# A change to a kernel

A Trainium2 kernel in raw Bass. Each change is traced through the code before it is run; then its result is given, and at the end why.

## The inputs

From the reference program:

~~~python
kernel_name = 'mk_recurrent_d2_jaxref_r4_41cfc6'
~~~

The reference program's inputs, by name, type and shape:

~~~text
L0_attn_x: float32 [4, 1024, 256]
L0_attn_qkv_w: float32 [256, 768]
L0_attn_qkv_b: float32 [768]
L0_attn_proj_w: float32 [256, 256]
L0_attn_proj_b: float32 [256]
L0_attn_rel_bias: float32 [127, 16]
L0_ffn_w_router: float32 [256, 32]
L0_ffn_w_gate: float32 [32, 256, 256]
L0_ffn_w_up: float32 [32, 256, 256]
L0_ffn_w_down: float32 [32, 256, 256]
L1_attn_Wq: float32 [256, 256]
L1_attn_bq: float32 [256]
L1_attn_Wk: float32 [256, 256]
L1_attn_bk: float32 [256]
L1_attn_Wv: float32 [256, 256]
L1_attn_bv: float32 [256]
L1_ffn_Wg: float32 [256, 8]
L1_ffn_bg: float32 [8]
L1_ffn_W1: float32 [8, 256, 1024]
L1_ffn_b1: float32 [8, 1024]
L1_ffn_W2: float32 [8, 1024, 256]
L1_ffn_b2: float32 [8, 256]
~~~

## The kernel

This version passes the check below. Parts that the changes do not touch are left out, as marked.

~~~python
import numpy as np
import concourse.bass as bass
from concourse import mybir
F32 = mybir.dt.float32
I32 = mybir.dt.int32
ALU = mybir.AluOpType
ACT = mybir.ActivationFunctionType
AX = mybir.AxisListType
P = 128
BATCH, SEQ, D = 4, 1024, 256
T = BATCH * SEQ
NT = T // P
KD = D // P
LN_EPS = 1e-5
HEADS, WIN = 16, 64
HD = D // HEADS
PAIRS = HEADS // 2
E0, F0 = 32, 256
CAP = -(-5 * T // (4 * E0))
SLOTS0 = E0 * CAP
E1, F1, TOPK = 8, 1024, 2
PAIR_SLOTS, SINGLE_SLOTS, PAIRS_BEFORE = T * TOPK // (2 * P), E1, 18
SLOT_TILES = [2] * PAIRS_BEFORE + [1] * SINGLE_SLOTS + [2] * (PAIR_SLOTS - PAIRS_BEFORE)
SLOT_AT = [*range(0, 2 * PAIRS_BEFORE, 2), *range(2 * PAIR_SLOTS, 2 * PAIR_SLOTS + SINGLE_SLOTS),
           *range(2 * PAIRS_BEFORE, 2 * PAIR_SLOTS, 2)]
NSLOT = len(SLOT_TILES)
TILES1 = sum(SLOT_TILES)
SLOTS1 = TILES1 * P
assert PAIRS_BEFORE % 2 == 0 and (T * TOPK + E1 * (P - 1)) // P <= TILES1
KF1, WEXP = F1 // P, KD * F1 + F1 // P * D + F1 // P + D
UNIT_EPS, TOPK_EPS = 1e-8, 1e-8
CONST_COLS = {}
def constants():
    p = np.arange(P)
    parts = [
# ... lines 36 to 40 left out
        ("iota0", np.tile(np.arange(E0), (P, 1))),
        ("iota0_low", np.tile(np.arange(E0) - E0, (P, 1))),
        ("iota1_low", np.tile(np.arange(E1) - E1, (P, 1))),
        ("token", (np.arange(NT) * P)[None, :] + p[:, None] + 1),
        ("row_no", np.tile(np.arange(P), (P, 1))),
        ("row_aside", T + 1 + np.arange(TILES1)[None, :] % 2 * P + p[:, None]),
        ("slot_start", np.tile(np.array(SLOT_AT) * P, (P, 1))),
    ]
    at = 0
# ... lines 50 to 63 left out
CONSTS = constants()
class Waits:
    def __init__(self, engine):
        self.engine, self.seen = engine, {}
    def wait_ge(self, sem, value):
        if self.seen.get(sem, 0) < value:
            self.engine.wait_ge(sem, value)
            self.seen[sem] = value
class Count:
    def __init__(self):
        self.n = 0
    def step(self):
        self.n += 1
        return 1
class Use:
    def __init__(self, bank, before, filled, emptied):
        self.bank, self.before, self.filled, self.emptied = bank, before, filled, emptied
class Banks:
    def __init__(self):
        self.fills, self.frees, self.use = [0] * 8, [0] * 8, {}
    def take(self, item, bank, frees=1):
        before = self.frees[bank]
        self.fills[bank] += 1
        self.frees[bank] += frees
        self.use[item] = Use(bank, before, self.fills[bank], self.frees[bank])
GT = 4 * CAP // P
GROUP = 4
UNITS, UW, UT, SR, PR0, STEPS = NT // 2, 4, 2 * P, 2, 3, 2 * NT
FIRST_TILES = 7
RR, TILES0, ROWS_AT_ONCE = 4, SLOTS0 // P, 8
FIRST_EXPERT_STEP = 8
POOL_STEPS = [*range(9), *range(50, STEPS)]
QUARTERS = NT // 4
def schedule0(banks):
    plan, turns = [], {"misc": 0, "gu": 0}
    def bank_of(kind):
        turns[kind] += 1
        return {"misc": (2, 3), "gu": (4, 5)}[kind][turns[kind] % 2]
    def add(what, *at):
        item = (what, *at)
        plan.append(item)
        if what in ("q", "v", "pturn", "oturn", "proj", "rows", "down"):
            banks.take(item, bank_of("misc"))
        elif what == "k":
            banks.take(item, bank_of("misc"), 2)
        elif what == "gu":
            banks.take(item, bank_of("gu"))
        elif what == "score":
            banks.take(item, at[0] % 2)
        elif what == "pv":
            banks.take((*item, 0), 6)
            banks.take((*item, 1), 7)
        elif what == "turn":
            layer, g = at
            for t in range(g, g + 8, 2):
                banks.take(("turn", layer, t // 2), (4, 5)[(t // 2) % 2])
        elif what == "logits0" and at[0] in (8, 24):
            banks.take(("logits0", at[0] // 16), 6 + at[0] // 16)
        elif what == "route0_count":
            for i in range(2):
                banks.take(("before0", i), 4 + i)
                banks.take(("total0", i), 6 + i)
        elif what == "route0_sum":
            banks.take(item, 4)
        elif what == "fold":
            for n in range(3):
                for c in range(KD):
                    banks.take(("wf", n, c), c)
            banks.take(("bf",), 2)
        elif what == "route1":
            banks.take(item, 4)
    def routing():
        for what in ("best", "hot", "count", "put", "rows", "sum", "known", "get", "gate"):
            add(f"route0_{what}")
            yield
# ... lines 139 to 191 left out
    def advance(generator, n=1):
        return [next(generator, generator) for _ in range(n)][-1] is generator
    route, ffn, combine = routing(), experts(), combination()
    def turned(g):
        add("turn", 0, g)
        add("logits0", g)
# ... lines 198 to 230 left out
    for _ in combine:
        pass
    return plan
CH = 2 * P
CHUNKS, PER_BATCH = T // CH, SEQ // CH
QQ, KK, VV = 0, 1, 2
HR, FIRST_H_BANK = 3, 2
WR = 3
XR = 3
YR = 6
ROW_GROUPS = [(k, t) for t in range(0, NT, ROWS_AT_ONCE) for k in range(TOPK)]
DX = D + E1
XS_AT = PAIRS_BEFORE + SINGLE_SLOTS
IN_ORDER = NSLOT - 8
PASS_AT_ONCE = 2
STORE_AT = IN_ORDER + QUARTERS // PASS_AT_ONCE + 1
FR, SR1, PR1 = 6, 3, 3
NO_ROW = 2 * T
def schedule1(banks):
    plan, turns = [], {"spectra": 0}
    def add(what, *at):
        item = (what, *at)
        plan.append(item)
        if what == "spectra":
            for n in (KK, VV, QQ):
                turns["spectra"] += 1
                banks.take(("spectra", at[0], n), turns["spectra"] % 2)
        elif what == "nyq_count":
            banks.take(("nyq_upto",), 2)
            banks.take(("nyq_total",), 3)
        elif what == "route1_count":
            banks.take(("before1",), 4)
            banks.take(("total1",), 5)
        elif what == "nyq_turn":
            banks.take(item, 6)
        elif what in ("rows_of", "inverse"):
            banks.take(item, 7)
        elif what == "xg_turn":
            banks.take(item, 6)
        elif what == "w1":
            if at[0] == 0:
                for c in range(HR):
                    banks.take((*item, c), FIRST_H_BANK + c)
        elif what == "w2":
            banks.take(item, 5)
# ... lines 276 to 286 left out
    for n in range(WR):
        add("load_weights", n)
    add("rows_of")
    for n in range(2):
        add("load_rows1", n)
    add("nyq_turn")
    add("spectra", 2)
    add("bind", 0)
    add("magnitudes", 1)
    add("route1_rest")
    add("xg_turn", 0)
    unstored = list(range(IN_ORDER, NSLOT))
    for n in range(NSLOT):
        ch = n + 1
        if n + 2 < NSLOT:
            add("load_rows1", n + 2)
        if n >= IN_ORDER:
            for q in range(QUARTERS)[PASS_AT_ONCE * (n - IN_ORDER):][:PASS_AT_ONCE]:
                add("load_pass", q)
        add("w1", n)
        if n + 1 < NSLOT:
            add("xg_turn", n + 1)
        passing = range(QUARTERS)[PASS_AT_ONCE * (n - 1 - IN_ORDER):][:PASS_AT_ONCE] if n > IN_ORDER else ()
        if n > IN_ORDER:
            add("final", n - 1)
        for q in passing:
            add("pass", q)
        if ch + 2 < CHUNKS:
            add("spectra", ch + 2)
        if ch < CHUNKS:
# ... lines 317 to 319 left out
            add("magnitudes", ch + 1)
        if ch - 1 < CHUNKS:
            add("inverse", ch - 1)
        for q in passing:
            add("store_pass", q)
        add("y1_out", n)
        if IN_ORDER <= n + 1 < NSLOT:
            add("load_sums", n + 1)
        if n + WR < NSLOT:
            add("load_weights", n + WR)
        if XS_AT <= n < XS_AT + QUARTERS:
            add("load_xs", n - XS_AT)
        if n >= STORE_AT:
            for _ in range(2):
                add("store_final", unstored.pop(0))
    for n in unstored[:-1]:
        add("store_final", n)
    add("final", NSLOT - 1)
    add("store_final", NSLOT - 1)
    add("last")
    return plan
def build(nc, a, out):
    top, SBUF_END = [16512], 229344
    def place(name, shape, dtype=F32):
        size = 4
        for n in shape[1:]:
            size *= n
        t = nc.alloc_sbuf_tensor_at(name, list(shape), dtype, offset=top[0])
        top[0] += -(-size // 32) * 32
        assert top[0] <= SBUF_END, (name, top[0])
        return t
    def dram(name, shape):
        return nc.dram_tensor(name, shape, F32, kind="Internal").ap()
    signal = nc.alloc_semaphore
    PS = nc.alloc_psum_tensor("PS", [P, 8, 512], F32)
# ... lines 355 to 359 left out
    free = [signal(f"bank{b}_free") for b in range(8)]
    xn0_dram, result0 = dram("xn0_dram", (T, D)), dram("result0", (SLOTS0, D))
    xn0_view = xn0_dram.rearrange("(t p) d -> p t d", p=P)
    xn_dram, sums = dram("xn_dram", (T, DX)), dram("sums", (T + 2 * P, D))
    wf_dram = dram("wf_dram", (P, 3 * KD * (D + 1)))
    xs_dram = dram("xs_dram", (T, 2 * D))
    x_view = a["x"].rearrange("(t p) d -> p t d", p=P)
    xs_view = xs_dram.rearrange("(t p) (h d) -> p h t d", p=P, h=2)
    x1_view = xs_view[:, 0, :, :]
    xn_view = xn_dram.rearrange("(t p) d -> p t d", p=P)
    out_view = out.rearrange("(t p) d -> p t d", p=P)
    sums_view = sums[0:T, :].rearrange("(t p) d -> p t d", p=P)
    const = place("const", [P, CONSTS[0].shape[1]])
    C = {n: const[:, lo:hi] for n, (lo, hi) in CONST_COLS.items()}
    ident = C["ident"]
# ... lines 375 to 377 left out
    token_of = place("token_of", [P, TILES1], I32)
    sum_to = place("sum_to", [P, TILES1], I32)
# ... lines 380 to 385 left out
    NB = D + 1
    RN = E1 + 3
# ... lines 388 to 394 left out
    X = place("X", [P, NT, D])
    xn_base = top[0]
    XN = place("XN", [P, NT, D])
    after_xn = top[0]
    XT = place("XT", [P, NT // 2, KD, 2 * P])
    s_base = top[0]
    S = place("S", [P, NT, D])
# ... lines 402 to 429 left out
    KB = place("KB", [P, KD, UW, 4, WIN])
    VW = 2 * HD + 1
    VB = place("VB", [P, 2, 2, PAIRS, 2, VW])
# ... lines 433 to 436 left out
    PT = place("PT", [P, 2, KD, 4, P])
    after_pt = top[0]
    inv_sum = place("inv_sum", [P, KD, 4, 2])
    O = place("O", [P, 2, PAIRS, HD])
    OT = place("OT", [P, 2, P])
# ... lines 442 to 487 left out
    slot_f = place("slot_f", [P, TOPK, NT])
    slot1 = place("slot1", [P, TOPK, NT], I32)
    weight1 = place("weight1", [P, TOPK, NT])
    number1 = place("number1", [P, TOPK, NT])
    turn_of = tmp1[:, 0:2 * TOPK * NT // E1, :].rearrange("p (a k n) e -> p a k (n e)", a=2, k=TOPK)
    weight_of = place("weight_of", [P, 2, NT, E1])
    tile_i = place("tile_i", [P, TOPK, NT], I32)
    tile_f = place("tile_f", [P, TOPK, NT])
    in_tile = place("in_tile", [P, TOPK, NT])
# ... lines 497 to 501 left out
    row_token = place("row_token", [P, TILES1])
# ... lines 503 to 515 left out
    Z = place("Z", [P, 3, 3, 2, CH])
    SQ = place("SQ", [P, 2, 3, 2, CH])
    MAG = place("MAG", [P, 3, 3, CH])
    PR = place("PR", [P, 2, 4, CH])
    RUN = place("RUN", [P, 2, 2, CH])
    U = place("U", [P, 2, 2, CH])
    s1 = place("s1", [P, 2, 2, D])
    KF = KF1
    top[0] = persistent_top
    WE = place("WE", [P, WR, WEXP])
# ... lines 526 to 528 left out
    b1 = [WE[:, i, KD * F1 + KF * D:KD * F1 + KF * D + KF] for i in range(WR)]
    b2 = [WE[:, i, WEXP - D:WEXP] for i in range(WR)]
    top[0] = persistent_top + -(-4 * WR * WEXP // 32) * 32
    xg = place("xg", [P, XR, 2, DX])
    xgT = place("xgT", [P, 2, KD, 2 * P])
    chosen = place("chosen", [P, NSLOT, E1])
    part_w = place("part_w", [P, 2, 2, E1])
    slot_w = place("slot_w", [P, 2, 2])
    assert top[0] <= after_xn
    top[0] = s_base
    hT = place("hT", [P, 2, KF, 2 * P])
    y1 = place("y1", [P, YR, 2, D])
    so_far = place("so_far", [P, 2, 2, D])
    assert top[0] <= work
    top[0] = after_xn
    xs = [place(f"xs{q}", [P, 2, 4, D]) for q in range(QUARTERS // 2)]
    assert top[0] <= s_base
    top[0] = work
    xs += [place(f"xs{q}", [P, 2, 4, D]) for q in range(QUARTERS // 2, QUARTERS)]
    sums_of = place("sums_of", [P, PR1, 4, D])
    gate_of = place("gate_of", [P, 4, D])
    xs_of = place("xs_of", [P, SR1, 2, 2 * D])
    fin = place("fin", [P, FR, 2, D])
    const_in = signal("const_in")
    x_in = [signal(f"x{q}_in") for q in range(QUARTERS)]
# ... lines 554 to 560 left out
    route, count_ready, reset_ready = signal("route"), signal("count_ready"), signal("reset_ready")
# ... lines 562 to 579 left out
    x1_saved, xn_saved = signal("x1_saved"), signal("xn_saved")
    def wait_layer0_end(w):
        u = use["proj", NT - 1]
        w.wait_ge(free[u.bank], u.emptied)
        for i in range(2):
            w.wait_ge(y0_out[i], 16 * E0)
# ... lines 586 to 589 left out
    centered1, exp1_ready, hot1_ready, slot1_ready = signal("centered1"), signal("exp1_ready"), signal("hot1_ready"), signal("slot1_ready")
# ... lines 591 to 595 left out
    rows_cut, hot_tile_found, hot_tile_ready = signal("rows_cut"), signal("hot_tile_found"), signal("hot_tile_ready")
    hot_row_ready, hot_used = signal("hot_row_ready"), signal("hot_used")
    row_step, rows_ready, number_step = signal("row_step"), signal("rows_ready"), signal("number_step")
    we_in = [signal(f"weights{i}_in") for i in range(WR)]
    xg_in = [signal(f"xg{i}_in") for i in range(XR)]
    y1_out = signal("y1_out")
    sums_zeroed, weights_saved = signal("sums_zeroed"), signal("weights_saved")
    weight_step, chosen_ready, slot_w_step, y_biased, y_summed = (signal("weight_step"), signal("chosen_ready"),
                                                                  signal("slot_w_step"), signal("y_biased"), signal("y_summed"))
    so_far_in = [signal(f"so_far{i}_in") for i in range(2)]
    gated_pass, gate_step, pass_ready, pass_stored = (signal("gated_pass"), signal("gate_step"), signal("pass_ready"),
                                                      signal("pass_stored"))
    xs_of_in = [signal(f"xs_of{i}_in") for i in range(SR1)]
    gated_fin, fin_step, fin_ready = signal("gated_fin"), signal("fin_step"), signal("fin_ready")
    stored = [signal(f"stored{i}") for i in range(2)]
    def wait_x_free(w):
        w.wait_ge(x1_saved, 16 * QUARTERS)
        w.wait_ge(xn_saved, 16 * (NT // 8))
        last = use["turn", 1, NT // 2 - 1]
        w.wait_ge(full[last.bank], last.filled)
    def wait_rows_known(w):
        w.wait_ge(rows_ready, 3)
        w.wait_ge(weights_saved, 16)
        w.wait_ge(chosen_ready, 1)
    def wait_attn1_end(w):
        for i in range(2):
            w.wait_ge(s1_saved[i], 16 * (CHUNKS // 2))
        w.wait_ge(ran, 2 * CHUNKS)
        w.wait_ge(summed, 2 * CHUNKS)
    def wait_sums(w, n):
        w.wait_ge(y1_out, 16 * sum(SLOT_TILES[:n + 1]))
    def tensor(e):
        w = Waits(e)
        def fill_from(u):
            w.wait_ge(free[u.bank], u.before)
        def emptied(item):
            w.wait_ge(free[use[item].bank], use[item].emptied)
        def turn(layer, g):
            w.wait_ge(const_in, 16)
            for pair in range(g // 2, g // 2 + 4):
                u = use["turn", layer, pair]
                fill_from(u)
                out_v = PS[:, u.bank, :].rearrange("p (k n) -> p k n", k=KD)
                for k in range(KD):
                    for j in range(2):
                        w.wait_ge(ln_xn, NT * layer + 2 * pair + j + 1)
                        m = e.transpose(out_v[:, k, j * P:(j + 1) * P], XN[:, 2 * pair + j, k * P:(k + 1) * P], ident)
                m.then_inc(full[u.bank], 1)
# ... lines 644 to 819 left out
        for what, *at in plan1:
# ... lines 821 to 875 left out
            elif what == "xg_turn":
# ... lines 877 to 880 left out
                out_v = PS[:, u.bank, :].rearrange("p (k n) -> p k n", k=KD)
                for j in range(SLOT_TILES[n]):
                    for k in range(KD):
                        m = e.transpose(out_v[:, k, j * P:(j + 1) * P], xg[:, n % XR, j, k * P:(k + 1) * P], ident)
                m.then_inc(full[u.bank], 1)
            elif what == "w1":
                n, = at
# ... lines 888 to 910 left out
    def vector(e):
        w = Waits(e)
        step, nyq_n, inv_n, bind_n = Count(), Count(), Count(), Count()
        def filled_by(u):
            w.wait_ge(full[u.bank], u.filled)
# ... lines 916 to 941 left out
        def over_experts(v, n_e):
            return v.unsqueeze(2).to_broadcast([P, NT, n_e])
        def over_tiles(v, n_e):
            return v.unsqueeze(1).to_broadcast([P, NT, n_e])
        def routed():
            w.wait_ge(route, step.n)
        def first_best(scores, best, iota_low, n_e, tmp, hot, first):
            routed()
            e.tensor_tensor(tmp, scores, over_experts(best, n_e), ALU.is_equal).then_inc(route, step.step())
            routed()
            e.scalar_tensor_tensor(out=tmp, in0=tmp, scalar=-float(n_e), in1=over_tiles(iota_low, n_e), op0=ALU.mult,
                                   op1=ALU.add).then_inc(route, step.step())
            routed()
            e.tensor_reduce(first, tmp, AX.X, ALU.min).then_inc(route, step.step())
            routed()
            e.tensor_scalar(first, first, float(n_e), None, ALU.add).then_inc(route, step.step())
            routed()
            return e.tensor_tensor(hot, over_tiles(iota_low, n_e), over_experts(first, n_e), ALU.is_equal)
        def make_reset(reset):
            e.memset(reset, 1.0).then_inc(route, step.step())
            routed()
            e.memset(reset[:, :, 0:1], 0.0).then_inc(reset_ready, 1)
# ... lines 964 to 986 left out
        for what, *at in plan0:
# ... lines 988 to 1151 left out
            elif what == "proj":
                t, = at
                u = use["proj", t]
                filled_by(u)
                w.wait_ge(sums_zeroed, 16)
                if t >= FIRST_TILES:
                    w.wait_ge(gate_ready, 1)
                    w.wait_ge(rows0_known, 1)
# ... lines 1160 to 1199 left out
        def nyq_done():
            w.wait_ge(nyq_step, nyq_n.n)
        def inv_done():
            w.wait_ge(inv_step, inv_n.n)
        for what, *at in plan1:
# ... lines 1205 to 1274 left out
            elif what == "route1_slots":
# ... lines 1276 to 1319 left out
                    e.tensor_reduce(slot_f[:, k, :], tmp1[:, :, :], AX.X, ALU.add).then_inc(route, step.step())
                routed()
                e.tensor_copy(slot1[:, :, :], slot_f[:, :, :]).then_inc(slot1_ready, 1)
                for i, (least, shift) in enumerate(((PAIRS_BEFORE * 2 * P, SINGLE_SLOTS * P),
                                                    (PAIR_SLOTS * 2 * P, -(PAIR_SLOTS - PAIRS_BEFORE) * 2 * P - SINGLE_SLOTS * P))):
                    e.tensor_scalar(turn_of[:, i, :, :], slot_f[:, :, :], float(least), float(shift), ALU.is_ge,
                                    ALU.mult).then_inc(number_step, 1)
                w.wait_ge(number_step, 2)
                e.tensor_tensor(turn_of[:, 0, :, :], turn_of[:, 0, :, :], turn_of[:, 1, :, :], ALU.add).then_inc(number_step, 1)
                w.wait_ge(number_step, 3)
                e.tensor_tensor(turn_of[:, 0, :, :], turn_of[:, 0, :, :], slot_f[:, :, :], ALU.add).then_inc(number_step, 1)
                w.wait_ge(number_step, 4)
                for k in range(TOPK):
                    e.tensor_tensor(number1[:, k, :], turn_of[:, 0, k, :], turn_of[:, 0, 1 - k, :], ALU.is_gt).then_inc(
                        number_step, 1)
                w.wait_ge(slot1_ready, 1)
                e.tensor_scalar(tile_i[:, :, :], slot1[:, :, :], P.bit_length() - 1, None, ALU.logical_shift_right).then_inc(
                    route, step.step())
                routed()
                e.tensor_copy(tile_f[:, :, :], tile_i[:, :, :]).then_inc(route, step.step())
                routed()
                e.scalar_tensor_tensor(out=in_tile[:, :, :], in0=tile_f[:, :, :], scalar=-float(P), in1=slot_f[:, :, :],
                                       op0=ALU.mult, op1=ALU.add).then_inc(rows_cut, 1)
                w.wait_ge(number_step, 4 + TOPK)
                e.scalar_tensor_tensor(out=number1[:, :, :], in0=number1[:, :, :], scalar=float(T),
                                       in1=C["token"].unsqueeze(1).to_broadcast([P, TOPK, NT]), op0=ALU.mult,
                                       op1=ALU.add).then_inc(rows_cut, 1)
# ... lines 1347 to 1370 left out
            elif what == "rows_of":
# ... lines 1372 to 1396 left out
                e.tensor_tensor(row_empty[:, :], row_empty[:, :], C["row_aside"], ALU.mult).then_inc(row_step, 1)
                e.tensor_scalar(row_later[:, :], row_later[:, :], -float(NO_ROW), float(NO_ROW), ALU.mult,
                                ALU.add).then_inc(row_step, 1)
                e.tensor_scalar(row_v[:, :], row_token[:, :], 0.0, None, ALU.max).then_inc(row_step, 1)
                w.wait_ge(row_step, 7)
                e.tensor_copy(token_of[:, :], row_v[:, :]).then_inc(rows_ready, 1)
                e.tensor_tensor(row_to[:, 0, :], row_empty[:, :], row_token[:, :], ALU.add).then_inc(row_step, 1)
                e.tensor_tensor(row_to[:, 1, :], row_later[:, :], row_v[:, :], ALU.add).then_inc(row_step, 1)
                w.wait_ge(row_step, 9)
                e.tensor_copy(sum_to[:, :], row_to[:, 0, :]).then_inc(rows_ready, 1)
                e.tensor_copy(out_to[:, :], row_to[:, 1, :]).then_inc(rows_ready, 1)
            elif what == "route1_weights":
# ... lines 1409 to 1475 left out
            elif what == "w2":
# ... lines 1477 to 1479 left out
                w.wait_ge(chosen_ready, 1)
                if n >= 2:
                    w.wait_ge(y_summed, sum(SLOT_TILES[:n - 1]))
                e.tensor_tensor(part_w[:, i, 0:tiles, :], xg[:, n % XR, 0:tiles, D:DX],
                                chosen[:, n, :].unsqueeze(1).to_broadcast([P, tiles, E1]), ALU.mult).then_inc(slot_w_step, 1)
                w.wait_ge(slot_w_step, 2 * n + 1)
                e.tensor_reduce(slot_w[:, i, 0:tiles], part_w[:, i, 0:tiles, :], AX.X, ALU.add).then_inc(slot_w_step, 1)
# ... lines 1487 to 1497 left out
                for j in range(tiles):
                    if n < IN_ORDER:
                        e.tensor_scalar(y1[:, n % YR, j, :], y1[:, n % YR, j, :], slot_w[:, i, j:j + 1], None,
                                        ALU.mult).then_inc(y_summed, 1)
                    else:
                        w.wait_ge(so_far_in[i], 16 * sum(SLOT_TILES[IN_ORDER + (n - IN_ORDER) % 2:n + 1:2]))
                        e.scalar_tensor_tensor(out=y1[:, n % YR, j, :], in0=y1[:, n % YR, j, :],
                                               scalar=slot_w[:, i, j:j + 1], in1=so_far[:, i, j, :], op0=ALU.mult,
                                               op1=ALU.add).then_inc(y_summed, 1)
            elif what == "pass":
                q, = at
# ... lines 1509 to 1531 left out
    def scalar(e):
        w = Waits(e)
        def filled_by(u):
            w.wait_ge(full[u.bank], u.filled)
# ... lines 1536 to 1673 left out
        for what, *at in plan1:
# ... lines 1675 to 1738 left out
            elif what == "final":
                n, = at
                i, nth = n % FR, n - IN_ORDER
                w.wait_ge(y_summed, sum(SLOT_TILES[:n + 1]))
                if n - FR >= IN_ORDER:
                    w.wait_ge(stored[n % 2], 16 * sum(SLOT_TILES[IN_ORDER + n % 2:n - FR + 1:2]))
                e.activation(fin[:, i, 0:SLOT_TILES[n], :], y1[:, n % YR, 0:SLOT_TILES[n], :], ACT.Tanh, bias=0.0,
                             scale=0.5).then_inc(gated_fin, 1)
    def gpsimd(e):
        w = Waits(e)
        def load_rows0(n):
            w.wait_ge(rows0_known, 1)
            w.wait_ge(xn0_saved, 16 * (NT // 8))
            w.wait_ge(ln_xn, NT)
            if n >= RR:
                u = use["rows", n - RR]
                w.wait_ge(full[u.bank], u.filled)
            e.indirect_dma_start(
                out=rows0[:, n % RR, :], out_offset=None, in_=xn0_dram,
                in_offset=bass.IndirectOffsetOnAxis(ap=token0_of[:, n:n + 1], axis=0), bounds_check=T - 1,
                oob_is_err=False).then_inc(rows_in[n % RR], 16)
        e.memset(S[:, 0, :], 0.0).then_inc(filled, 1)
        w.wait_ge(filled, 1)
        w.wait_ge(x_in[-1], 16)
        e.dma_start(sums.rearrange("(p r) d -> p r d", p=P),
                    S[:, 0:1, :].to_broadcast([P, NT + 2, D])).then_inc(sums_zeroed, 16)
        e.memset(KB[:, :, :, :, :], 0.0).then_inc(filled, 1)
        e.memset(VB[:, :, :, :, :, :], 0.0).then_inc(filled, 1)
        w.wait_ge(filled, 3)
# ... lines 1768 to 1813 left out
        for what, *at in plan1:
# ... lines 1815 to 1831 left out
            elif what == "load_rows1":
                n, = at
                w.wait_ge(rows_ready, 1)
                if n < XR:
                    wait_x_free(w)
                    w.wait_ge(weights_saved, 16)
                else:
                    last = use["xg_turn", n - XR]
                    w.wait_ge(full[last.bank], last.filled)
                    w.wait_ge(slot_w_step, 2 * (n - XR) + 1)
                for j in range(SLOT_TILES[n]):
                    tile = SLOT_AT[n] + j
                    e.indirect_dma_start(
                        out=xg[:, n % XR, j, :], out_offset=None, in_=xn_dram,
                        in_offset=bass.IndirectOffsetOnAxis(ap=token_of[:, tile:tile + 1], axis=0), bounds_check=T - 1,
                        oob_is_err=False).then_inc(xg_in[n % XR], 16)
            elif what == "y1_out":
                n, = at
                w.wait_ge(rows_ready, 3)
                w.wait_ge(y_summed, sum(SLOT_TILES[:n + 1]))
                if n == 0:
                    w.wait_ge(sums_zeroed, 16)
                elif n < IN_ORDER:
                    wait_sums(w, n - 1)
                else:
                    for q in range(min(PASS_AT_ONCE * (n + 1 - IN_ORDER), QUARTERS)):
                        w.wait_ge(x_in[q], 80)
                for j in range(SLOT_TILES[n]):
                    tile = SLOT_AT[n] + j
                    e.indirect_dma_start(
                        out=sums, out_offset=bass.IndirectOffsetOnAxis(ap=sum_to[:, tile:tile + 1], axis=0),
                        in_=y1[:, n % YR, j, :], in_offset=None, bounds_check=T + 2 * P - 1, oob_is_err=True,
                        compute_op=ALU.add if n < IN_ORDER else ALU.bypass).then_inc(y1_out, 16)
            elif what == "load_sums":
                n, = at
                w.wait_ge(rows_ready, 1)
                wait_sums(w, n - 1)
                w.wait_ge(y_summed, sum(SLOT_TILES[:n - 1]))
                for j in range(SLOT_TILES[n]):
                    tile = SLOT_AT[n] + j
                    e.indirect_dma_start(
                        out=so_far[:, n % 2, j, :], out_offset=None, in_=sums[0:T, :],
                        in_offset=bass.IndirectOffsetOnAxis(ap=token_of[:, tile:tile + 1], axis=0), bounds_check=T - 1,
                        oob_is_err=False).then_inc(so_far_in[n % 2], 16)
                if n >= IN_ORDER:
                    r = n % SR1
                    wait_attn1_end(w)
                    w.wait_ge(x1_saved, 16 * QUARTERS)
                    if n - SR1 >= IN_ORDER:
                        w.wait_ge(fin_ready, n - SR1 - IN_ORDER + 1)
                    for j in range(SLOT_TILES[n]):
                        tile = SLOT_AT[n] + j
                        e.indirect_dma_start(
                            out=xs_of[:, r, j, :], out_offset=None, in_=xs_dram,
                            in_offset=bass.IndirectOffsetOnAxis(ap=token_of[:, tile:tile + 1], axis=0), bounds_check=T - 1,
                            oob_is_err=False).then_inc(xs_of_in[r], 16)
            elif what == "store_final":
                n, = at
                i = n % FR
# ... lines 1891 to 1893 left out
                for j in range(SLOT_TILES[n]):
                    tile = SLOT_AT[n] + j
                    e.indirect_dma_start(
                        out=out, out_offset=bass.IndirectOffsetOnAxis(ap=out_to[:, tile:tile + 1], axis=0),
                        in_=fin[:, i, j, :], in_offset=None, bounds_check=T - 1, oob_is_err=False).then_inc(stored[n % 2], 16)
            elif what == "last":
                for i in range(2):
                    w.wait_ge(stored[i], 16 * sum(SLOT_TILES[IN_ORDER + i::2]))
    def sync(e):
        w = Waits(e)
        def load_gate_up(ex):
            if ex >= 2:
                u = use["gu", ex - 2, 1]
                w.wait_ge(full[u.bank], u.filled)
            for n, name in enumerate(("w_gate", "w_up")):
                e.dma_start(wgt0[:, ex % 2, n, :, :], a[name][ex].rearrange("(k p) n -> p k n", p=P)).then_inc(gu_in[ex % 2], 16)
        def load_down(ex):
            if ex >= 2:
                u = use["down", ex - 2]
                w.wait_ge(full[u.bank], u.filled)
            e.dma_start(wgt0[:, ex % 2, 2, :, :], a["w_down"][ex].rearrange("(k p) n -> p k n", p=P)).then_inc(dn_in[ex % 2], 16)
# ... lines 1915 to 1960 left out
                q, = at
                w.wait_ge(x1_ready, q + 1)
                e.dma_start(x1_view[:, 4 * q:4 * q + 4, :], X[:, 4 * q:4 * q + 4, :]).then_inc(x1_saved, 16)
        def load_xs(q):
            four = slice(4 * q, 4 * q + 4)
            for half in range(2):
                e.dma_start(xs[q][:, half, :, :], xs_view[:, half, four, :]).then_inc(x_in[q], 16)
        for what, *at in plan1:
            if what == "layer1_first":
                u = use["v", UNITS - 1]
# ... lines 1971 to 2024 left out
def kernel(**inputs):
# ... lines 2026 to 2051 left out
    for name, v in data.items():
        arrays[f"in_{name}"] = np.ascontiguousarray(v)
        a[name] = nc.dram_tensor(f"in_{name}", v.shape, mybir.dt.from_np(v.dtype), kind="ExternalInput").ap()
    out = nc.dram_tensor("out", (T, D), F32, kind="ExternalOutput").ap()
# ... lines 2056 to 2059 left out
~~~

## The check

Each version is built for the chip and then run in the instruction-level simulator with its race detector on. The run must end, and the outputs must be finite and agree with the reference within bounds. A version can fail by a data race, a semaphore race, a deadlock, NaN or inf, wrong values, a read of memory that it has not written, or a refusal by the build. The simulator fills memory that was never written with NaN and refuses most reads of bytes that still belong to an earlier tile.

## Change 1, to the kernel above

~~~diff
--- before.py
+++ after.py
@@ -20,9 +20,10 @@
 SLOTS0 = E0 * CAP
 E1, F1, TOPK = 8, 1024, 2
 PAIR_SLOTS, SINGLE_SLOTS, PAIRS_BEFORE = T * TOPK // (2 * P), E1, 18
-SLOT_TILES = [2] * PAIRS_BEFORE + [1] * SINGLE_SLOTS + [2] * (PAIR_SLOTS - PAIRS_BEFORE)
-SLOT_AT = [*range(0, 2 * PAIRS_BEFORE, 2), *range(2 * PAIR_SLOTS, 2 * PAIR_SLOTS + SINGLE_SLOTS),
-           *range(2 * PAIRS_BEFORE, 2 * PAIR_SLOTS, 2)]
+MIXED = range(PAIRS_BEFORE, PAIRS_BEFORE + SINGLE_SLOTS)
+SLOT_TILES = [2] * PAIRS_BEFORE + [1, 2] * SINGLE_SLOTS + [2] * (PAIR_SLOTS - MIXED.stop)
+SLOT_AT = [*range(0, 2 * MIXED.start, 2), *[at for n in MIXED for at in (2 * PAIR_SLOTS + n - MIXED.start, 2 * n)],
+           *range(2 * MIXED.stop, 2 * PAIR_SLOTS, 2)]
 NSLOT = len(SLOT_TILES)
 TILES1 = sum(SLOT_TILES)
 SLOTS1 = TILES1 * P
@@ -43,7 +44,7 @@
         ("iota1_low", np.tile(np.arange(E1) - E1, (P, 1))),
         ("token", (np.arange(NT) * P)[None, :] + p[:, None] + 1),
         ("row_no", np.tile(np.arange(P), (P, 1))),
-        ("row_aside", T + 1 + np.arange(TILES1)[None, :] % 2 * P + p[:, None]),
+        ("row_aside", 3 * T + 1 + np.arange(TILES1)[None, :] % 2 * P + p[:, None]),
         ("slot_start", np.tile(np.array(SLOT_AT) * P, (P, 1))),
     ]
     at = 0
@@ -236,15 +237,14 @@
 QQ, KK, VV = 0, 1, 2
 HR, FIRST_H_BANK = 3, 2
 WR = 3
-XR = 3
+XR = 4
 YR = 6
 ROW_GROUPS = [(k, t) for t in range(0, NT, ROWS_AT_ONCE) for k in range(TOPK)]
 DX = D + E1
-XS_AT = PAIRS_BEFORE + SINGLE_SLOTS
-IN_ORDER = NSLOT - 8
+XS_AT = PAIRS_BEFORE
+IN_ORDER = NSLOT - 6
 PASS_AT_ONCE = 2
-STORE_AT = IN_ORDER + QUARTERS // PASS_AT_ONCE + 1
-FR, SR1, PR1 = 6, 3, 3
+FR, SR1, PR1 = 5, 2, 3
 NO_ROW = 2 * T
 def schedule1(banks):
     plan, turns = [], {"spectra": 0}
@@ -287,7 +287,7 @@
     for n in range(WR):
         add("load_weights", n)
     add("rows_of")
-    for n in range(2):
+    for n in range(XR - 1):
         add("load_rows1", n)
     add("nyq_turn")
     add("spectra", 2)
@@ -295,22 +295,21 @@
     add("magnitudes", 1)
     add("route1_rest")
     add("xg_turn", 0)
-    unstored = list(range(IN_ORDER, NSLOT))
+    def passes(n):
+        return range(QUARTERS)[PASS_AT_ONCE * (n - IN_ORDER):][:PASS_AT_ONCE] if n >= IN_ORDER else ()
     for n in range(NSLOT):
         ch = n + 1
-        if n + 2 < NSLOT:
-            add("load_rows1", n + 2)
-        if n >= IN_ORDER:
-            for q in range(QUARTERS)[PASS_AT_ONCE * (n - IN_ORDER):][:PASS_AT_ONCE]:
-                add("load_pass", q)
+        if n + XR - 1 < NSLOT:
+            add("load_rows1", n + XR - 1)
+        for q in passes(n):
+            add("load_pass", q)
+        for q in passes(n - 1):
+            add("pass", q)
         add("w1", n)
         if n + 1 < NSLOT:
             add("xg_turn", n + 1)
-        passing = range(QUARTERS)[PASS_AT_ONCE * (n - 1 - IN_ORDER):][:PASS_AT_ONCE] if n > IN_ORDER else ()
         if n > IN_ORDER:
             add("final", n - 1)
-        for q in passing:
-            add("pass", q)
         if ch + 2 < CHUNKS:
             add("spectra", ch + 2)
         if ch < CHUNKS:
@@ -320,19 +319,17 @@
             add("magnitudes", ch + 1)
         if ch - 1 < CHUNKS:
             add("inverse", ch - 1)
-        for q in passing:
-            add("store_pass", q)
-        add("y1_out", n)
+        if n + 1 < NSLOT:
+            add("y1_out", n)
         if IN_ORDER <= n + 1 < NSLOT:
             add("load_sums", n + 1)
+        for q in passes(n - 1):
+            add("store_pass", q)
         if n + WR < NSLOT:
             add("load_weights", n + WR)
-        if XS_AT <= n < XS_AT + QUARTERS:
-            add("load_xs", n - XS_AT)
-        if n >= STORE_AT:
-            for _ in range(2):
-                add("store_final", unstored.pop(0))
-    for n in unstored[:-1]:
+        if XS_AT <= n < XS_AT + 2 * QUARTERS and n < IN_ORDER:
+            add("load_xs", *divmod(n - XS_AT, 2))
+    for n in range(IN_ORDER, NSLOT - 1):
         add("store_final", n)
     add("final", NSLOT - 1)
     add("store_final", NSLOT - 1)
@@ -360,15 +357,15 @@
     free = [signal(f"bank{b}_free") for b in range(8)]
     xn0_dram, result0 = dram("xn0_dram", (T, D)), dram("result0", (SLOTS0, D))
     xn0_view = xn0_dram.rearrange("(t p) d -> p t d", p=P)
-    xn_dram, sums = dram("xn_dram", (T, DX)), dram("sums", (T + 2 * P, D))
+    xn_dram, table = dram("xn_dram", (T, DX)), dram("table", (3 * T + 2 * P, D))
     wf_dram = dram("wf_dram", (P, 3 * KD * (D + 1)))
-    xs_dram = dram("xs_dram", (T, 2 * D))
+    of_token = table[0:3 * T, :].rearrange("(t h) d -> t (h d)", h=3)
     x_view = a["x"].rearrange("(t p) d -> p t d", p=P)
-    xs_view = xs_dram.rearrange("(t p) (h d) -> p h t d", p=P, h=2)
+    xs_view = table[0:3 * T, :].rearrange("(t p h) d -> p h t d", p=P, h=3)
     x1_view = xs_view[:, 0, :, :]
     xn_view = xn_dram.rearrange("(t p) d -> p t d", p=P)
     out_view = out.rearrange("(t p) d -> p t d", p=P)
-    sums_view = sums[0:T, :].rearrange("(t p) d -> p t d", p=P)
+    sums_view = xs_view[:, 2, :, :]
     const = place("const", [P, CONSTS[0].shape[1]])
     C = {n: const[:, lo:hi] for n, (lo, hi) in CONST_COLS.items()}
     ident = C["ident"]
@@ -529,7 +526,7 @@
     b1 = [WE[:, i, KD * F1 + KF * D:KD * F1 + KF * D + KF] for i in range(WR)]
     b2 = [WE[:, i, WEXP - D:WEXP] for i in range(WR)]
     top[0] = persistent_top + -(-4 * WR * WEXP // 32) * 32
-    xg = place("xg", [P, XR, 2, DX])
+    xg = [place(f"xg{i}", [P, 2, DX]) for i in range(XR - 1)]
     xgT = place("xgT", [P, 2, KD, 2 * P])
     chosen = place("chosen", [P, NSLOT, E1])
     part_w = place("part_w", [P, 2, 2, E1])
@@ -538,7 +535,7 @@
     top[0] = s_base
     hT = place("hT", [P, 2, KF, 2 * P])
     y1 = place("y1", [P, YR, 2, D])
-    so_far = place("so_far", [P, 2, 2, D])
+    xg.append(place(f"xg{XR - 1}", [P, 2, DX]))
     assert top[0] <= work
     top[0] = after_xn
     xs = [place(f"xs{q}", [P, 2, 4, D]) for q in range(QUARTERS // 2)]
@@ -547,7 +544,7 @@
     xs += [place(f"xs{q}", [P, 2, 4, D]) for q in range(QUARTERS // 2, QUARTERS)]
     sums_of = place("sums_of", [P, PR1, 4, D])
     gate_of = place("gate_of", [P, 4, D])
-    xs_of = place("xs_of", [P, SR1, 2, 2 * D])
+    xs_of = place("xs_of", [P, SR1, 2, 3 * D])
     fin = place("fin", [P, FR, 2, D])
     const_in = signal("const_in")
     x_in = [signal(f"x{q}_in") for q in range(QUARTERS)]
@@ -602,7 +599,6 @@
     sums_zeroed, weights_saved = signal("sums_zeroed"), signal("weights_saved")
     weight_step, chosen_ready, slot_w_step, y_biased, y_summed = (signal("weight_step"), signal("chosen_ready"),
                                                                   signal("slot_w_step"), signal("y_biased"), signal("y_summed"))
-    so_far_in = [signal(f"so_far{i}_in") for i in range(2)]
     gated_pass, gate_step, pass_ready, pass_stored = (signal("gated_pass"), signal("gate_step"), signal("pass_ready"),
                                                       signal("pass_stored"))
     xs_of_in = [signal(f"xs_of{i}_in") for i in range(SR1)]
@@ -881,7 +877,7 @@
                 out_v = PS[:, u.bank, :].rearrange("p (k n) -> p k n", k=KD)
                 for j in range(SLOT_TILES[n]):
                     for k in range(KD):
-                        m = e.transpose(out_v[:, k, j * P:(j + 1) * P], xg[:, n % XR, j, k * P:(k + 1) * P], ident)
+                        m = e.transpose(out_v[:, k, j * P:(j + 1) * P], xg[n % XR][:, j, k * P:(k + 1) * P], ident)
                 m.then_inc(full[u.bank], 1)
             elif what == "w1":
                 n, = at
@@ -1153,7 +1149,7 @@
                 t, = at
                 u = use["proj", t]
                 filled_by(u)
-                w.wait_ge(sums_zeroed, 16)
+                w.wait_ge(sums_zeroed, 32)
                 if t >= FIRST_TILES:
                     w.wait_ge(gate_ready, 1)
                     w.wait_ge(rows0_known, 1)
@@ -1320,27 +1316,26 @@
                     e.tensor_reduce(slot_f[:, k, :], tmp1[:, :, :], AX.X, ALU.add).then_inc(route, step.step())
                 routed()
                 e.tensor_copy(slot1[:, :, :], slot_f[:, :, :]).then_inc(slot1_ready, 1)
-                for i, (least, shift) in enumerate(((PAIRS_BEFORE * 2 * P, SINGLE_SLOTS * P),
-                                                    (PAIR_SLOTS * 2 * P, -(PAIR_SLOTS - PAIRS_BEFORE) * 2 * P - SINGLE_SLOTS * P))):
-                    e.tensor_scalar(turn_of[:, i, :, :], slot_f[:, :, :], float(least), float(shift), ALU.is_ge,
-                                    ALU.mult).then_inc(number_step, 1)
+                w.wait_ge(slot1_ready, 1)
+                e.tensor_scalar(tile_i[:, :, :], slot1[:, :, :], P.bit_length() - 1, None, ALU.logical_shift_right).then_inc(
+                    route, step.step())
+                routed()
+                e.tensor_copy(tile_f[:, :, :], tile_i[:, :, :]).then_inc(route, step.step())
+                routed()
+                e.scalar_tensor_tensor(out=in_tile[:, :, :], in0=tile_f[:, :, :], scalar=-float(P), in1=slot_f[:, :, :],
+                                       op0=ALU.mult, op1=ALU.add).then_inc(rows_cut, 1)
+                last_pair, aside = 2 * PAIR_SLOTS, 2 * MIXED.start - 0.5 - 2 * 2 * PAIR_SLOTS
+                e.tensor_scalar(turn_of[:, 1, :, :], tile_f[:, :, :], float(last_pair), None, ALU.is_ge).then_inc(number_step, 1)
+                w.wait_ge(number_step, 1)
+                e.scalar_tensor_tensor(out=turn_of[:, 0, :, :], in0=tile_f[:, :, :], scalar=aside, in1=turn_of[:, 1, :, :],
+                                       op0=ALU.add, op1=ALU.mult).then_inc(number_step, 1)
                 w.wait_ge(number_step, 2)
-                e.tensor_tensor(turn_of[:, 0, :, :], turn_of[:, 0, :, :], turn_of[:, 1, :, :], ALU.add).then_inc(number_step, 1)
+                e.tensor_tensor(turn_of[:, 0, :, :], turn_of[:, 0, :, :], tile_f[:, :, :], ALU.add).then_inc(number_step, 1)
                 w.wait_ge(number_step, 3)
-                e.tensor_tensor(turn_of[:, 0, :, :], turn_of[:, 0, :, :], slot_f[:, :, :], ALU.add).then_inc(number_step, 1)
-                w.wait_ge(number_step, 4)
                 for k in range(TOPK):
                     e.tensor_tensor(number1[:, k, :], turn_of[:, 0, k, :], turn_of[:, 0, 1 - k, :], ALU.is_gt).then_inc(
                         number_step, 1)
-                w.wait_ge(slot1_ready, 1)
-                e.tensor_scalar(tile_i[:, :, :], slot1[:, :, :], P.bit_length() - 1, None, ALU.logical_shift_right).then_inc(
-                    route, step.step())
-                routed()
-                e.tensor_copy(tile_f[:, :, :], tile_i[:, :, :]).then_inc(route, step.step())
-                routed()
-                e.scalar_tensor_tensor(out=in_tile[:, :, :], in0=tile_f[:, :, :], scalar=-float(P), in1=slot_f[:, :, :],
-                                       op0=ALU.mult, op1=ALU.add).then_inc(rows_cut, 1)
-                w.wait_ge(number_step, 4 + TOPK)
+                w.wait_ge(number_step, 3 + TOPK)
                 e.scalar_tensor_tensor(out=number1[:, :, :], in0=number1[:, :, :], scalar=float(T),
                                        in1=C["token"].unsqueeze(1).to_broadcast([P, TOPK, NT]), op0=ALU.mult,
                                        op1=ALU.add).then_inc(rows_cut, 1)
@@ -1398,11 +1393,12 @@
                 e.tensor_scalar(row_later[:, :], row_later[:, :], -float(NO_ROW), float(NO_ROW), ALU.mult,
                                 ALU.add).then_inc(row_step, 1)
                 e.tensor_scalar(row_v[:, :], row_token[:, :], 0.0, None, ALU.max).then_inc(row_step, 1)
-                w.wait_ge(row_step, 7)
+                e.tensor_scalar(row_token[:, :], row_token[:, :], 3.0, 2.0, ALU.mult, ALU.add).then_inc(row_step, 1)
+                w.wait_ge(row_step, 8)
                 e.tensor_copy(token_of[:, :], row_v[:, :]).then_inc(rows_ready, 1)
                 e.tensor_tensor(row_to[:, 0, :], row_empty[:, :], row_token[:, :], ALU.add).then_inc(row_step, 1)
                 e.tensor_tensor(row_to[:, 1, :], row_later[:, :], row_v[:, :], ALU.add).then_inc(row_step, 1)
-                w.wait_ge(row_step, 9)
+                w.wait_ge(row_step, 10)
                 e.tensor_copy(sum_to[:, :], row_to[:, 0, :]).then_inc(rows_ready, 1)
                 e.tensor_copy(out_to[:, :], row_to[:, 1, :]).then_inc(rows_ready, 1)
             elif what == "route1_weights":
@@ -1480,7 +1476,7 @@
                 w.wait_ge(chosen_ready, 1)
                 if n >= 2:
                     w.wait_ge(y_summed, sum(SLOT_TILES[:n - 1]))
-                e.tensor_tensor(part_w[:, i, 0:tiles, :], xg[:, n % XR, 0:tiles, D:DX],
+                e.tensor_tensor(part_w[:, i, 0:tiles, :], xg[n % XR][:, 0:tiles, D:DX],
                                 chosen[:, n, :].unsqueeze(1).to_broadcast([P, tiles, E1]), ALU.mult).then_inc(slot_w_step, 1)
                 w.wait_ge(slot_w_step, 2 * n + 1)
                 e.tensor_reduce(slot_w[:, i, 0:tiles], part_w[:, i, 0:tiles, :], AX.X, ALU.add).then_inc(slot_w_step, 1)
@@ -1500,9 +1496,9 @@
                         e.tensor_scalar(y1[:, n % YR, j, :], y1[:, n % YR, j, :], slot_w[:, i, j:j + 1], None,
                                         ALU.mult).then_inc(y_summed, 1)
                     else:
-                        w.wait_ge(so_far_in[i], 16 * sum(SLOT_TILES[IN_ORDER + (n - IN_ORDER) % 2:n + 1:2]))
+                        w.wait_ge(xs_of_in[i], 16 * sum(SLOT_TILES[IN_ORDER + (n - IN_ORDER) % SR1:n + 1:SR1]))
                         e.scalar_tensor_tensor(out=y1[:, n % YR, j, :], in0=y1[:, n % YR, j, :],
-                                               scalar=slot_w[:, i, j:j + 1], in1=so_far[:, i, j, :], op0=ALU.mult,
+                                               scalar=slot_w[:, i, j:j + 1], in1=xs_of[:, i, j, 2 * D:3 * D], op0=ALU.mult,
                                                op1=ALU.add).then_inc(y_summed, 1)
             elif what == "pass":
                 q, = at
@@ -1741,7 +1737,7 @@
                 i, nth = n % FR, n - IN_ORDER
                 w.wait_ge(y_summed, sum(SLOT_TILES[:n + 1]))
                 if n - FR >= IN_ORDER:
-                    w.wait_ge(stored[n % 2], 16 * sum(SLOT_TILES[IN_ORDER + n % 2:n - FR + 1:2]))
+                    w.wait_ge(stored[(n - FR) % 2], 16 * sum(SLOT_TILES[IN_ORDER + (n - FR - IN_ORDER) % 2:n - FR + 1:2]))
                 e.activation(fin[:, i, 0:SLOT_TILES[n], :], y1[:, n % YR, 0:SLOT_TILES[n], :], ACT.Tanh, bias=0.0,
                              scale=0.5).then_inc(gated_fin, 1)
     def gpsimd(e):
@@ -1760,8 +1756,10 @@
         e.memset(S[:, 0, :], 0.0).then_inc(filled, 1)
         w.wait_ge(filled, 1)
         w.wait_ge(x_in[-1], 16)
-        e.dma_start(sums.rearrange("(p r) d -> p r d", p=P),
-                    S[:, 0:1, :].to_broadcast([P, NT + 2, D])).then_inc(sums_zeroed, 16)
+        e.dma_start(table[0:3 * T, :].rearrange("(p r h) d -> p r h d", p=P, h=3)[:, :, 2, :],
+                    S[:, 0:1, :].to_broadcast([P, NT, D])).then_inc(sums_zeroed, 16)
+        e.dma_start(table[3 * T:, :].rearrange("(p r) d -> p r d", p=P),
+                    S[:, 0:1, :].to_broadcast([P, 2, D])).then_inc(sums_zeroed, 16)
         e.memset(KB[:, :, :, :, :], 0.0).then_inc(filled, 1)
         e.memset(VB[:, :, :, :, :, :], 0.0).then_inc(filled, 1)
         w.wait_ge(filled, 3)
@@ -1835,6 +1833,8 @@
                 if n < XR:
                     wait_x_free(w)
                     w.wait_ge(weights_saved, 16)
+                    if n == XR - 1:
+                        wait_rows_known(w)
                 else:
                     last = use["xg_turn", n - XR]
                     w.wait_ge(full[last.bank], last.filled)
@@ -1842,7 +1842,7 @@
                 for j in range(SLOT_TILES[n]):
                     tile = SLOT_AT[n] + j
                     e.indirect_dma_start(
-                        out=xg[:, n % XR, j, :], out_offset=None, in_=xn_dram,
+                        out=xg[n % XR][:, j, :], out_offset=None, in_=xn_dram,
                         in_offset=bass.IndirectOffsetOnAxis(ap=token_of[:, tile:tile + 1], axis=0), bounds_check=T - 1,
                         oob_is_err=False).then_inc(xg_in[n % XR], 16)
             elif what == "y1_out":
@@ -1850,7 +1850,7 @@
                 w.wait_ge(rows_ready, 3)
                 w.wait_ge(y_summed, sum(SLOT_TILES[:n + 1]))
                 if n == 0:
-                    w.wait_ge(sums_zeroed, 16)
+                    w.wait_ge(sums_zeroed, 32)
                 elif n < IN_ORDER:
                     wait_sums(w, n - 1)
                 else:
@@ -1859,32 +1859,24 @@
                 for j in range(SLOT_TILES[n]):
                     tile = SLOT_AT[n] + j
                     e.indirect_dma_start(
-                        out=sums, out_offset=bass.IndirectOffsetOnAxis(ap=sum_to[:, tile:tile + 1], axis=0),
-                        in_=y1[:, n % YR, j, :], in_offset=None, bounds_check=T + 2 * P - 1, oob_is_err=True,
+                        out=table, out_offset=bass.IndirectOffsetOnAxis(ap=sum_to[:, tile:tile + 1], axis=0),
+                        in_=y1[:, n % YR, j, :], in_offset=None, bounds_check=3 * T + 2 * P - 1, oob_is_err=True,
                         compute_op=ALU.add if n < IN_ORDER else ALU.bypass).then_inc(y1_out, 16)
             elif what == "load_sums":
                 n, = at
                 w.wait_ge(rows_ready, 1)
                 wait_sums(w, n - 1)
-                w.wait_ge(y_summed, sum(SLOT_TILES[:n - 1]))
+                r = n % SR1
+                wait_attn1_end(w)
+                w.wait_ge(x1_saved, 16 * QUARTERS)
+                if n - SR1 >= IN_ORDER:
+                    w.wait_ge(fin_ready, n - SR1 - IN_ORDER + 1)
                 for j in range(SLOT_TILES[n]):
                     tile = SLOT_AT[n] + j
                     e.indirect_dma_start(
-                        out=so_far[:, n % 2, j, :], out_offset=None, in_=sums[0:T, :],
+                        out=xs_of[:, r, j, :], out_offset=None, in_=of_token,
                         in_offset=bass.IndirectOffsetOnAxis(ap=token_of[:, tile:tile + 1], axis=0), bounds_check=T - 1,
-                        oob_is_err=False).then_inc(so_far_in[n % 2], 16)
-                if n >= IN_ORDER:
-                    r = n % SR1
-                    wait_attn1_end(w)
-                    w.wait_ge(x1_saved, 16 * QUARTERS)
-                    if n - SR1 >= IN_ORDER:
-                        w.wait_ge(fin_ready, n - SR1 - IN_ORDER + 1)
-                    for j in range(SLOT_TILES[n]):
-                        tile = SLOT_AT[n] + j
-                        e.indirect_dma_start(
-                            out=xs_of[:, r, j, :], out_offset=None, in_=xs_dram,
-                            in_offset=bass.IndirectOffsetOnAxis(ap=token_of[:, tile:tile + 1], axis=0), bounds_check=T - 1,
-                            oob_is_err=False).then_inc(xs_of_in[r], 16)
+                        oob_is_err=False).then_inc(xs_of_in[r], 16)
             elif what == "store_final":
                 n, = at
                 i = n % FR
@@ -1898,7 +1890,7 @@
                         in_=fin[:, i, j, :], in_offset=None, bounds_check=T - 1, oob_is_err=False).then_inc(stored[n % 2], 16)
             elif what == "last":
                 for i in range(2):
-                    w.wait_ge(stored[i], 16 * sum(SLOT_TILES[IN_ORDER + i::2]))
+                    w.wait_ge(stored[i], 16 * sum(SLOT_TILES[IN_ORDER + (i - IN_ORDER) % 2::2]))
     def sync(e):
         w = Waits(e)
         def load_gate_up(ex):
@@ -1961,10 +1953,8 @@
                 q, = at
                 w.wait_ge(x1_ready, q + 1)
                 e.dma_start(x1_view[:, 4 * q:4 * q + 4, :], X[:, 4 * q:4 * q + 4, :]).then_inc(x1_saved, 16)
-        def load_xs(q):
-            four = slice(4 * q, 4 * q + 4)
-            for half in range(2):
-                e.dma_start(xs[q][:, half, :, :], xs_view[:, half, four, :]).then_inc(x_in[q], 16)
+        def load_xs(q, half):
+            e.dma_start(xs[q][:, half, :, :], xs_view[:, half, 4 * q:4 * q + 4, :]).then_inc(x_in[q], 16)
         for what, *at in plan1:
             if what == "layer1_first":
                 u = use["v", UNITS - 1]
~~~

### Trace

1. Hunks in order.
- Constants: `SLOT_TILES`, `SLOT_AT` interleave single and pair slots; `row_aside` moves to 3T+1.
- `XR` 3→4, `XS_AT`=18, `IN_ORDER`=NSLOT-6, `FR`=5, `SR1`=2.
- `schedule1`: three row loads up front, `pass` before `w1`, no last `y1_out`, `load_xs` by halves, all `store_final` late.
- DRAM: `xs_dram` and `sums` merge into `table`, three rows per token.
- SBUF: `xg` becomes a list, its fourth buffer after `y1`; `so_far` goes; `xs_of` widens to 3D.
- `so_far_in` goes; `sums_zeroed` reaches 32; turn arithmetic is by tile; `row_token` is rescaled; `stored` waits change; gathers merge.

2. Slots by hand. PAIR_SLOTS=32, MIXED=18..25. Lengths: 18+16+6=40 slots, tiles 36+24+12=72, as before. `SLOT_AT`: slots 0..17 give 0..34; slots 18,19 give 64,36; slots 32,33 give 71,50; slots 34..39 give 52..62. Each tile appears once. `IN_ORDER`=34, so every late slot is a pair.

3. Does the turn number follow that order? `aside` = 36-0.5-128 = -92.5. For tile 64: 64-92.5+64 = 35.5, between 35 and 36. Tile 65 gives 37.5, tile 71 gives 49.5, between 49 and 50. Pair tiles keep their number. A token's two experts are in different slots, and `chosen[:, n, :]` is per slot, so no tie. Halves are exact in fp32.

4. Waits there: the tile shift waits `slot1_ready`, each following read has `routed()`, and `tile_f` is complete before the `turn_of` lines. `number_step` goes 1, 2, 3, then 5; the final wait is 3+TOPK=5. `turn_of` lies over `tmp1`, whose last reads were counted in `route` and waited on. `rows_cut` still gets two increments. Closed in printed lines.

5. Row indices. For a filled row, `row_token` becomes 3·token+2, which is part h=2 of `"(t p h) d"`. An empty row holds -1 (implied by the old T+1 constant): 3·(-1)+2=-1, plus 3T+1+… gives 3T upward, at most 3T+255. The bound is 3T+2P-1. Within one DMA the 128 aside rows differ by p. `row_v` is computed before the rescale, so `token_of` and `out_to` keep plain tokens.

6. Is the in-place rescale ordered? `row_v` reads `row_token` in the instruction before. That is a read before a write on one engine. The Trainium skill, on VectorE, states that the next op normally waits for the pipe to empty and warns only that a read after a write needs a semaphore. The later read of `row_token` waits `row_step` 8, and the two sums give 10. The counts agree; the exposed order is reader first, in a streaming engine with equal patterns.

7. Space. WE 3·4360·4=52320; three `xg` 6336; `xgT` 4096; `chosen` 1280; `part_w` 128; `slot_w` 32: 64192, below X plus XN, 65536, if `persistent_top` is where X starts; the `xg` total there is unchanged in any case. At `s_base`: hT 16384, y1 12288, xg3 2112, 30784 against the earlier 32768. `xs_of` is 2·2·768·4=12288, unchanged; `fin` shrinks. Fits.

8. xg3 lies in S[:, 28..30] bytes and is now written at n=0, where `so_far` was first written far later. Who used these bytes? `load_rows1` for n=3 runs `wait_x_free` and `wait_rows_known`: rows_ready 3, weights_saved 16, chosen_ready 1. The zero source is S[:, 0], not these bytes. Most overlays in lines 442 to 515 are left out; the added wait is after the routing vectors have finished, so it covers the route scratch that could be there.

9. xg reuse. At n=0 slot 3 loads; at n=1 slot 4 goes into xg0 after `xg_turn` 0 filled and `slot_w_step` 1. Both come from iteration 0 or earlier. Last: slot 39 at n=36 waits slot 35 likewise. No cycle.

10. Zeroing. `[:, :, 2, :]` of (p r h) has shape [P,NT,D]; the tail has 256 rows as [P,2,D]. Both are broadcast sources of the right shape. Two increments of 16, and both printed waits ask for 32, the full total, so no partial completion satisfies them.

11. Does the merged `table` make races? `y1_out` touches only h=2 or the tail; x1 and s1 saves touch h=0 and 1; `load_xs` reads halves 0 and 1. The bytes are disjoint. An indirect access judged as the whole tensor would conflict with sync DMAs here. The passing `y1_out` already issues two scatters of a slot with nothing between, so at least that overlap is not flagged, but both are on one queue; this remains a risk. The merged gather reads all three parts and waits `wait_sums(n-1)`, `wait_attn1_end` and `x1_saved`.

12. xs_of ring. Slot 34 uses r=0, 35 uses 1, 36 waits `fin_ready` 1, so final(34) has read it, and with it `y_summed`. Final(34) is in iteration 35 before `load_sums(36)`. In w2, i=n%2=n%SR1; sums for 34, 36, 38 are 32, 64, 96. Between slots the `fin_ready` wait stops two loads sharing a semaphore in flight. Closed.

13. fin ring. Slots 34..38 use 4,0,1,2,3; slot 39 uses 4 and waits stored[0] ≥ 32. Stores 36 and 38 also increment stored[0]. Could theirs meet it? Before the change, final(38) waited for store 32 while store 34 had the same semaphore, so the shape existed there; lines 1891 to 1893 hold the store's waits and are left out. If they serialise by parity from IN_ORDER + n % 2, 34 is even like 32 and the slice still holds. stored's last totals are 96 each. Not decidable further.

14. Deadlock. `load_pass` runs at 34..37, `pass` and `store_pass` at 35..38, all before store_final. `y1_out(35)` waits x_in[0..3], issued in iterations 34 and 35. Pass(0) needs only the load of iteration 34. Final(39) comes after store 34 on the plan. Skipped `y1_out(39)` has no reader: `load_sums(39)` waits only for 38.

15. `load_xs`: n=18..33 gives divmod (0,0)..(7,1), all sixteen halves before 34; x_in totals stay as before, 80. Inverse 15 is at n=15, so the earlier start is after attention. The sync call is left out; whether it passes both arguments is unseen.

16. Forecast: no printed line breaks. The riskiest new access is xg3 in the S region at n=0, closed by the added `wait_rows_known(w)`; next are the shared `table` on two queues and the stored[0] wait. A pass is expected, with a race as the leading alternative.

Verdict before the run: it passes the check (chance of passing: 73 in 100).

### Result

The version failed with a semaphore race.

~~~text
SemaphoreRace: Activation (I-10225) waits for semaphore $249 stored0 >= 32, which can be met by Pool (I-11387) (incremented it to 16), Pool (I-11390) (incremented it to 32) and also by Pool (I-11412) (incremented it to 80), Pool (I-11415) (incremented it to 96): on hardware the wait may pass after either.
~~~

## Trying a fix

Step 13 raised this. `final` 39 waits `stored0 >= 32`, counting Pool's store 34 (16, 32). Store 38 makes 80 and 96, store 36 the unlisted 48 and 64. `FR` 5 and late stores expose it. Each store must wait for its parity's earlier stores, which also covers `stored[1]` and adds no semaphore.

~~~diff
--- before.py
+++ after.py
@@ -1881,4 +1881,6 @@
                 n, = at
                 i = n % FR
+                if n - 2 >= IN_ORDER:
+                    w.wait_ge(stored[n % 2], 16 * sum(SLOT_TILES[IN_ORDER + (n - IN_ORDER) % 2:n - 1:2]))
                 w.wait_ge(fin_ready, n - IN_ORDER + 1)
                 w.wait_ge(pass_stored, 16 * QUARTERS)
~~~

Store 36 now waits for 32 and store 38 for 64, so every uncounted increment follows both increments that `final` 39 counts. Stores 37 and 39 wait for 32 and 64 on `stored[1]`. Each wait names stores issued earlier on Pool, so no cycle arises, and totals and space stay as they were. The remaining risk is a race in the shared `table` or early `xg` buffer that this message hid. Chance of passing: 80 in 100.

The patched version passed the check.

The pass confirms that ordering the later stores behind slot 34's removes the race; it does not show that the `stored[1]` waits are needed, and the patched version was not run on a chip. It cures the fault with more order than needed: "Each store must wait" is too strong, since only slot 34's two increments had to come before slot 36's, and slots 37 and 39 feed no partial wait. The overlap between stores of one parity is given up.

## Why change 1 failed

The deciding rule is on the Trainium skill's DMA page: the 16 engines finish independently, so two DMAs in flight on one semaphore can fill each other's count. A slow engine may still be reading slot 34's rows from `fin` when the `activation` overwrites them, and wrong rows would reach `out`. Before the change, `wait_sums(w, n - 1)` in `load_sums` 39 stood between the stores of slots 32 and 34.

The trace in hindsight. Step 13 asked the right question, then leaned on "so the shape existed there" and left it as "Not decidable further". Step 16 listed the wait as a risk, yet its "no printed line breaks" is false: the `stored` wait in `final` is printed, and it breaks. Step 13 also turned to the left-out lines 1891 to 1893. The diff of the fix shows two of them, the waits on `fin_ready` and `pass_stored`, and neither waits for an earlier store; the third is not printed, and the message shows that the order was missing all the same.

The shapes differ. In the passing kernel, store 32 was issued in iteration 37 and store 34 at the end of iteration 38. Between them, `load_sums` 39 waited for the full count of slot 38's scatters, issued after store 32. By the skill's DMA page, each SWDGE DMA posts from all 16 engines, and each increment lands after that engine's earlier writes. That wait therefore covered store 32 as well.

The change removed `STORE_AT` and put the stores in `for n in range(IN_ORDER, NSLOT - 1)`, with no printed completion wait between them. Step 12 had applied the right test to `xs_of_in`.

To carry over. When a change bunches DMAs that had other completion waits between them, list, for each partial-count wait on their shared semaphore, every DMA whose increments the wait does not count. Each of these must be ordered after the wait or after all the increments that it counts; if one is ordered after neither, a count of 32 does not identify the first slot's stores.
